# A change to a kernel

A Trainium2 kernel in raw Bass. Each change is traced through the code before it is run; then its result is given, and at the end why.

## The inputs

The reference program's inputs, by name, type and shape:

~~~text
x: float32 [8, 112, 512]
ctx_2048: float32 [8, 375, 512]
L0_xattn_q_w: float32 [512, 512]
L0_xattn_q_b: float32 [512]
L0_xattn_k_w: float32 [512, 512]
L0_xattn_k_b: float32 [512]
L0_xattn_v_w: float32 [512, 512]
L0_xattn_v_b: float32 [512]
L0_xattn_k_img_w: float32 [512, 512]
L0_xattn_k_img_b: float32 [512]
L0_xattn_v_img_w: float32 [512, 512]
L0_xattn_v_img_b: float32 [512]
L0_xattn_o_w: float32 [512, 512]
L0_xattn_o_b: float32 [512]
L0_xattn_norm_q_w: float32 [512]
L0_xattn_norm_k_w: float32 [512]
L0_xattn_norm_k_img_w: float32 [512]
L0_ffn_W1: float32 [8, 512, 1024]
L0_ffn_b1: float32 [8, 1024]
L0_ffn_W2: float32 [8, 1024, 1024]
L0_ffn_b2: float32 [8, 1024]
L0_ffn_W3: float32 [8, 1024, 512]
L0_ffn_b3: float32 [8, 512]
L0_ffn_Wg: float32 [512, 8]
L0_ffn_bg: float32 [8]
~~~

## The kernel

This version passes the check below. Parts that the changes do not touch are left out, as marked.

~~~python
from contextlib import ExitStack
import concourse.bass as bass
from concourse import mybir
F32 = mybir.dt.float32
F32R = mybir.dt.float32r
U32 = mybir.dt.uint32
I32 = mybir.dt.int32
ALU = mybir.AluOpType
ACT = mybir.ActivationFunctionType
AX = mybir.AxisListType
P = 128
B, L, D = 8, 112, 512
NC = D // P
NH, HD = 16, 32
IMG, KEYS = 257, 375
TXT = KEYS - IMG
IMGE = IMG + 1
KT = 3
TAIL = KEYS - 2 * P
TOK = L + KEYS
E, H = 8, 1024
T = B * L
BLOCK = 256
MAX_BLOCKS = (2 * T - E) // BLOCK + E
PIECE = 2048
PIECES = 8
LN_EPS, RMS_EPS = 1e-5, 1e-6
WQ, WKI, WK, WVI, WV, WO = range(6)
V_QB, V_KB, V_KIB, V_VB, V_VIB, V_NQ, V_NK, V_NKI = range(8)
# ... lines 30 to 41 left out
FIRST, LAST, DONE = 0, B - 1, B
def tile_use(name, b):
# ... lines 44 to 47 left out
    elif isinstance(b, int) and b == FIRST:
        g = len(SLOT) - 2 + before_o
    elif isinstance(b, int) and b >= LAST:
        g = 15 * LAST + 12 + {"v2": 0, "o": b - LAST + 1}[name]
# ... lines 52 to 58 stand in the diff
def cross_attention_moe(nc, x, ctxT, ctx_last, wT, vecs, o_b, wg, bg, experts, b12, b3, out):
    with ExitStack() as ctx:
        def sb(name, shape, dt=F32):
            return ctx.enter_context(nc.sbuf_tensor(name, shape, dt))
# ... lines 63 to 66 left out
        slots_d = nc.dram_tensor("slots_d", ((MAX_BLOCKS + 1) * BLOCK, D), F32).ap()
        x1_d = nc.dram_tensor("x1_d", (B, L, D), F32).ap()
        vlast_d = nc.dram_tensor("vlast_d", (B, D), F32).ap()
        w2 = sb("w2", [P, 12 * PIECE], F32R)
        c2 = sb("c2", [P, 3000], F32R)
        scr = sb("scr", [P, 14768])
        xn2 = sb("xn2", [P, B, D])
        xb, xn, xr, x1 = sb("xb", [P, D]), sb("xn", [P, D]), sb("xr", [P, D]), sb("x1", [P, D])
# ... lines 75 to 77 left out
        ident, ones = sb("ident", [P, P]), sb("ones", [P, P])
        upper, iota = sb("upper", [P, P]), sb("iota", [P, P])
        vec = sb("vec", [P, 8, NC])
        vbias, nq = sb("vbias", [P, NC]), sb("nq", [P, NC])
        obr = sb("obr", [P, D])
        wgs, bgr = sb("wgs", [P, NC, E]), sb("bgr", [P, E])
# ... lines 84 to 86 left out
        st2, mv2, ve2, rs2 = sb("st2", [P, 6]), sb("mv2", [P, 2]), sb("ve2", [P, 1]), sb("rs2", [P, 1])
        msb, rr = sb("msb", [P, 4]), sb("rr", [P, 4])
        nmax, sums, rsum = sb("nmax", [P, 4, 2]), sb("sums", [P, 4, 2]), sb("rsum", [P, 4, 2])
        xlT = sb("xlT", [P, NC, B])
        xl2 = sb("xl2", [P, 2, NC, B], F32R)
        vlast = x1[0:B, :]
        off = [0]
# ... lines 94 to 101 stand in the diff
        sqf = sq.rearrange("p c k -> p (c k)")
        ssum = sqf[:, 0:512]
        diag = sqf[:, 2 * TOK:2 * TOK + 512]
# ... lines 105 to 139 stand in the diff
        hL = [w2[:, (9 + 2 * i) * PIECE:(10 + 2 * i) * PIECE].rearrange("p (c n) -> p c n", c=8) for i in range(2)]
# ... lines 141 to 147 stand in the diff
        pvb = psum("pvb", [P, 512])
        hid = [tiles[:, 0, :], tiles[:, 1, :], tiles[:, 2, :], pvb[:, :]]
        xTb = scores
        yb = ptb
        S = {n: sem(n) for n in (
            "vec_in", "small_in", "aggr", "rows_done", "held", "experts_over", "wh_done", "wl_done", "xl_in", "xlh", "xll", "consts", "zeroed", "zero_stored",
            "vbias_done", "nq_done", "vlast_mm", "vlast_sb", "vlast_out",
            "x_in", "c_in", "ch_done", "cl_done", "xr_in", "xr_ob", "ln1_stats", "ln1_mv", "ln1_var", "ln1_rstd", "xn_done",
            "ln2_stats", "ln2_mv", "ln2_var", "ln2_rstd", "xn2_done", "xh_done", "xl_done",
# ... lines 157 to 163 stand in the diff
        tile_free = [sem(f"tile_free{i}") for i in range(3)]
        wraw_in = [sem(f"wraw_in{i}") for i in range(2)]
        raw_in = [sem(f"raw_in{i}") for i in range(4)]
        fin_in = [sem(f"fin_in{i}") for i in range(4)]
        x1_in = [sem(f"x1_in{i}") for i in range(4)]
        out_done = [sem(f"out_done{i}") for i in range(4)]
        def taken(eng, name, b):
            bank, cnt = tile_use(name, b)
            eng.wait_ge(tile_free[bank], cnt + 1)
# ... lines 173 to 181 left out
        fixed = lambda b, v: isinstance(b, int) and b == v
        has_prep = lambda b: not (fixed(b, LAST) or fixed(b, DONE))
        has_tail = lambda b: not (fixed(b, -1) or fixed(b, FIRST))
        has_heads = lambda b: not (fixed(b, -1) or fixed(b, DONE))
# ... lines 186 to 190 left out
        def _(sp):
# ... lines 192 to 202 left out
            def body(b, p):
                if has_prep(b):
                    if not isinstance(b, int) or b < LAST - 1:
                        sp.wait_ge(S["ch_done"], 2 * (b + 2))
                        sp.wait_ge(S["cl_done"], 2 * (b + 2))
                        sp.dma_start(cr, ctxT[bass.ds(b + 2, 1)].rearrange("a p c k -> (a p) c k")).then_inc(S["c_in"], 16)
                        sp.wait_ge(S["xn_done"], b + 2)
                        sp.dma_start(xb[0:L, :], x[bass.ds(b + 2, 1)].rearrange("a p d -> (a p) d")).then_inc(S["x_in"], 16)
                if fixed(b, -1):
                    sp.wait_ge(S["zeroed"], 1)
                    zero = xn2[:, :, :].rearrange("p b d -> p (b d)")
                    rows = slots_d.shape[0] // P
                    flat = slots_d.rearrange("(p r) d -> p (r d)", r=rows)
                    for r in range(0, rows, B):
                        n = min(B, rows - r) * D
                        sp.dma_start(flat[:, r * D:r * D + n], zero[:, 0:n]).then_inc(S["zero_stored"], 16)
                    sp.wait_ge(S["vlast_sb"], 1)
                    sp.dma_start(vlast_d, vlast).then_inc(S["vlast_out"], 16)
# ... lines 221 to 231 stand in the diff
            with sp.Fori(0, (B - 2) // 2 - 1) as i:
                body(2 * i + 1, 1)
                body(2 * i + 2, 0)
            body(LAST - 2, 1)
# ... lines 236 to 250 stand in the diff
                    e = sp.value_load(ebi[0:1, bass.ds(j + 1, 1)], min_val=0, max_val=E - 1)
                    sp.wait_ge(S["xT_ready"], j + 1)
                    sp.dma_start(xs, slots_d[bass.ds((j + 1) * BLOCK, BLOCK), :].rearrange("(t p) d -> p t d", p=P)).then_inc(S["xs_in"], 16)
                    for pc in range(PIECES):
                        sp.wait_ge(S["eh_done"], PIECES * j + pc + 5)
                        sp.wait_ge(S["el_done"], PIECES * j + pc + 5)
                        sp.dma_start(raw[pc % 4], experts[bass.ds(e, 1), pc].rearrange("a p n -> (a p) n")).then_inc(raw_in[pc % 4], 16)
                    sp.wait_ge(S["y_sb"], j + 1)
                    sp.dma_start(slots_d[bass.ds(j * BLOCK, BLOCK), :].rearrange("(t p) d -> p t d", p=P), ys).then_inc(S["y_out"], 16)
                    sp.wait_ge(S["y_out"], 16 * (j + 1))
                    sp.sem_inc(S["held"], 1)
            for slot in range(4):
                sp.wait_ge(raw_in[slot], 16 * 2 * (used + 1))
# ... lines 264 to 283 left out
        def _(pool):
# ... lines 285 to 296 left out
            def rstd(b_count, mv, ve, rs, tag):
                pool.wait_ge(S[tag + "_mv"], b_count)
                pool.tensor_tensor(ve[0:L, :], mv[0:L, 1:2], lneps[0:L, :], ALU.add).then_inc(S[tag + "_var"], 1)
                pool.wait_ge(S[tag + "_var"], b_count)
                pool.tensor_tensor(rs[0:L, :], ve[0:L, :], mhalf[0:L, 0:1], ALU.pow).then_inc(S[tag + "_rstd"], 1)
            def head_queries(b, p, c):
                pool.wait_ge(S["q_done"], b + 1)
                if not (fixed(b, 0) and c < 2):
                    pool.wait_ge(S["s_ready"], NH * b + 4 * (c - 1))
                pool.tensor_tensor(qz[:, c % 2, :, :], qn[:, p, c:c + 1, :].to_broadcast([P, 4, L]),
                                   rows_of[:, :].unsqueeze(2).to_broadcast([P, 4, L]), ALU.mult).then_inc(S["qz_done"], 1)
            def body(b, p):
                if has_heads(b):
                    head_queries(b, p, 1)
# ... lines 311 to 320 stand in the diff
                if has_heads(b):
                    head_queries(b, p, 3)
                if has_prep(b):
                    n = b + 1
                    pool.wait_ge(S["squares"], (NC + 2) * (n + 1))
                    pool.tensor_tensor(sq[:, 0:2, :], sq[:, 0:2, :], sq[:, 2:4, :], ALU.add).then_inc(S["sum_a"], 1)
                    pool.wait_ge(S["sum_a"], n + 1)
                    pool.tensor_tensor(sq[:, 0, :], sq[:, 0, :], sq[:, 1, :], ALU.add).then_inc(S["sum_b"], 1)
                    taken(pool, "ms", b)
                    pool.tensor_tensor(rr[:, :], msb[:, :], mhalf[:, :], ALU.pow).then_inc(S["r_done"], 1)
                    pool.wait_ge(S["r_done"], n + 1)
                    if fixed(b, -1):
                        pool.wait_ge(S["nq_done"], 3)
# ... lines 334 to 341 stand in the diff
                    pool.indirect_dma_start(
                        out=slots_d, out_offset=bass.IndirectOffsetOnAxis(ap=slotu[0:L, c, b:b + 1], axis=0),
                        in_=xn2[0:L, b, :], in_offset=None).then_inc(S["scattered"], 16)
            pool.wait_ge(S["experts_over"], 1)
            for b in range(B):
                if b >= 4:
                    pool.wait_ge(S["fin_b"], b - 3)
                for c in range(2):
                    pool.indirect_dma_start(
                        out=fin[b % 4][1 + c][0:L, :], out_offset=None, in_=slots_d,
                        in_offset=bass.IndirectOffsetOnAxis(ap=slotu[0:L, c, b:b + 1], axis=0)).then_inc(fin_in[b % 4], 16)
        @block.scalar
        def _(act):
# ... lines 355 to 362 left out
            act.activation(xl2[:, 0, :, :], xlT[:, :, :], ACT.Copy).then_inc(S["xlh"], 1)
            def stage(name, b, p):
# ... lines 365 to 367 left out
                bank, cnt = tile_use(name, b)
                if name == "xT":
                    act.wait_ge(tile_ready[bank], cnt + 1)
                    act.activation(xs2[:, 0, :, :], tiles[:, bank, 0:NC * L].rearrange("p (c q) -> p c q", c=NC),
                                   ACT.Copy).then_inc(S["xh_done"], 1)
                if name in ("v0", "v1", "v2"):
# ... lines 374 to 380 stand in the diff
                if name in ("qt", "kt"):
                    rows = L if name == "qt" else TXT
                    act.wait_ge(tile_ready[bank], cnt + 1)
                    act.activation(xn[0:rows, :], tiles[0:rows, bank, :], ACT.Copy).then_inc(tile_free[bank], 1)
# ... lines 385 to 394 stand in the diff
                act.activation(probs[0:L, s, 0:IMG], scores[0:L, h % 2, 0:IMG], ACT.Exp,
                               bias=nmax[0:L, s, 0:1], accum_out=sums[0:L, s, 0:1])
                act.activation(probs[0:L, s, IMG:KEYS], scores[0:L, h % 2, IMG:KEYS], ACT.Exp,
                               bias=nmax[0:L, s, 1:2], accum_out=sums[0:L, s, 1:2]).then_inc(S["exp_done"], 1)
            def take_transposed(b, h):
                act.wait_ge(S["t_ready"], NH * b + h + 1)
                if not (fixed(b, 0) and h < 8):
                    act.wait_ge(S["pv_ready"], NC * b + h // 4 - 1)
                act.activation(probT[:, h % 8, :, :], ptb[:, h % 2, 0:KT * L].rearrange("p (t q) -> p t q", t=KT),
                               ACT.Copy).then_inc(S["pt_done"], 1)
# ... lines 405 to 410 stand in the diff
                        split_ctx(act, b + 2, 0)
                    if fixed(b, -1) and h in WEIGHTS_AT:
                        split_weights(WEIGHTS_AT[h])
                    if h == 2 and has_tail(b):
# ... lines 415 to 422 left out
                    if h in (6, 10, 14) and has_heads(b):
                        take_attended(b, (h - 6) // 4)
                    for name in STAGE_AT[h]:
                        if has(name, b):
# ... lines 427 to 457 stand in the diff
            with act.Fori(0, MAX_BLOCKS) as j:
                with act.If(j < used):
                    e = act.value_load(ebi[0:1, bass.ds(j, 1)], min_val=0, max_val=E - 1)
                    for pc in range(PIECES):
                        if pc < 6:
# ... lines 463 to 468 left out
                        if pc < 6:
                            act.wait_ge(S["hid_ready"], 16 * j + CHUNKS[pc][-1] + 1)
# ... lines 471 to 476 left out
        def _(dve):
# ... lines 478 to 489 left out
                dve.tensor_tensor(cL[:, :, PARTS[i]], cr[:, :, PARTS[i]], cH[:, :, PARTS[i]].bitcast(F32), ALU.subtract).then_inc(S["cl_done"], 1)
# ... lines 491 to 495 left out
            def ln_apply(count, dst, src, mv, rs, tag, done):
                dve.wait_ge(S[tag + "_rstd"], count)
                dve.tensor_scalar(dst, src[0:L, :], mv[0:L, 0:1], rs[0:L, 0:1], ALU.subtract, ALU.mult).then_inc(S[done], 1)
            def split_weights(i):
                dve.wait_ge(S["wh_done"], i + 1)
                dve.tensor_tensor(wL(ORDER[i]), raw_w[i % 2], wH(ORDER[i]).bitcast(F32), ALU.subtract).then_inc(S["wl_done"], 1)
# ... lines 502 to 505 left out
            ln_stats(1, xb, st1, mv1, "ln1")
            split_weights(1)
            ln_apply(1, xn[0:L, :], xb, mv1, rs1, "ln1", "xn_done")
# ... lines 509 to 515 stand in the diff
            def stage(name, b, p):
                n = b + 1
                bank, cnt = tile_use(name, b)
                tile = tiles[:, bank, :]
                if name in ("v0", "v1", "v2", "qt", "kt"):
                    return
                if name == "o":
                    dve.wait_ge(tile_ready[bank], cnt + 1)
                    dve.wait_ge(S["xr_ob"], b)
                    dve.tensor_tensor(x1[0:L, :], tile[0:L, :], xr[0:L, :], ALU.add).then_inc(tile_free[bank], 1)
                    return
                if name == "rb":
                    dve.wait_ge(tile_ready[bank], cnt + 1)
# ... lines 529 to 534 left out
                if name == "xT":
                    dve.wait_ge(S["xh_done"], n + 1)
                    dve.tensor_tensor(xs2[:, 1, :, :], tile[:, 0:NC * L].rearrange("p (c q) -> p c q", c=NC),
                                      xs2[:, 0, :, :].bitcast(F32), ALU.subtract).then_inc(tile_free[bank], 1)
                    return
                dve.wait_ge(tile_ready[bank], cnt + 1)
                if name == "q":
                    dve.tensor_tensor(qn[:, 1 - p, :, :], tile[:, 0:NC * L].rearrange("p (c q) -> p c q", c=NC),
                                      vec[:, V_QB, :].unsqueeze(2).to_broadcast([P, NC, L]), ALU.add).then_inc(tile_free[bank], 1)
# ... lines 544 to 554 stand in the diff
                dve.tensor_reduce(nmax[0:L, h % 4, 1:2], scores[0:L, h % 2, IMG:KEYS], AX.X, ALU.max, negate=True).then_inc(S["max_done"], 1)
            def normalise(b, h):
                s = h % 4
                dve.wait_ge(S["exp_done"], NH * b + h + 1)
                dve.reciprocal(rsum[0:L, s, :], sums[0:L, s, :]).then_inc(S["rsum_done"], 1)
                dve.wait_ge(S["rsum_done"], NH * b + h + 1)
                dve.tensor_scalar(probs[0:L, s, 0:IMG], probs[0:L, s, 0:IMG], rsum[0:L, s, 0:1], None, ALU.mult)
                dve.tensor_scalar(probs[0:L, s, IMG:KEYS], probs[0:L, s, IMG:KEYS], rsum[0:L, s, 1:2], None,
                                  ALU.mult).then_inc(S["p_ready"], 1)
            def attended_low(b, g):
# ... lines 565 to 570 stand in the diff
                        split_weights(WEIGHTS_AT[h])
                    if fixed(b, -1) and h == 15:
                        dve.wait_ge(S["wl_done"], 6)
                        dve.memset(probs[:, :, KEYS:KT * P], 0.0)
                    if has_heads(b):
# ... lines 576 to 583 left out
                    if h in KEYS_AT and (has_prep if h == 15 else has_heads)(b):
                        c, step = KEYS_AT[h]
                        bank = tile_use("rb", b + step)[0]
                        normalise_keys(tiles[:, bank, :], p if step else 1 - p, c)
                        if c == NC - 1:
                            dve.wait_ge(S["k_done"], NC * (b + 1))
                            dve.sem_inc(tile_free[bank], 1)
# ... lines 591 to 597 left out
                    if h == 3 and has_prep(b) and not fixed(b, -1):
                        ln_apply(b + 2, xn[0:L, :], xb, mv1, rs1, "ln1", "xn_done")
                    if h == 5 and has_tail(b):
                        dve.wait_ge(tile_free[tile_use("o", b)[0]], tile_use("o", b)[1] + 1)
                        ln_stats(b, x1, st2, mv2, "ln2")
# ... lines 603 to 617 stand in the diff
                steps[0] += 1
                ins.then_inc(S["route"], 1)
# ... lines 620 to 629 stand in the diff
            after(dve.tensor_reduce(sm[0:L, :], ex[0:L], AX.X, ALU.add))
            after(dve.reciprocal(rc[0:L, :], sm[0:L, :]))
            after(dve.tensor_tensor(gw[0:L], ex[0:L], bc(rc[0:L, :].unsqueeze(2), full), ALU.mult))
            for b in range(B):
                last = dve.max(top[0:L, b, :], gw[0:L, b, :])
# ... lines 635 to 637 left out
            after(last)
            after(dve.tensor_copy(tif[0:L], topi[0:L, :, :]))
            dve.tensor_copy(topw[0:L, 0, :], top[0:L, :, 0])
            dve.tensor_copy(topw[0:L, 1, :], top[0:L, :, 1])
            number = bc(iota[0:L, 0:E].unsqueeze(1), full)
# ... lines 643 to 684 stand in the diff
            with dve.Fori(0, MAX_BLOCKS) as j:
                with dve.If(j < used):
                    e = dve.value_load(ebi[0:1, bass.ds(j, 1)], min_val=0, max_val=E - 1)
                    for pc in range(PIECES):
                        if pc < 6:
                            for m in CHUNKS[pc]:
# ... lines 691 to 694 left out
                                dve.tensor_tensor(hL[lay][:, c, :], gel[:, m % 4, :], hH[lay][:, c, :].bitcast(F32),
                                                  ALU.subtract).then_inc(S["hl_done"], 1)
# ... lines 697 to 709 left out
        def _(pe):
# ... lines 711 to 714 left out
            def stage(name, lo, hi, b, p):
                n = b + 1
                bank, cnt = tile_use(name, b)
# ... lines 718 to 720 left out
                if name in ("xT", "q", "kx"):
# ... lines 722 to 725 left out
                    rows = TXT if name == "kx" else L
                    for c in range(NC):
                        mm = pe.transpose(tile[:, c * rows:(c + 1) * rows], xn[0:rows, c * P:(c + 1) * P], ident[0:rows, 0:rows])
                elif name in ("qt", "kt"):
# ... lines 730 to 732 left out
                    rows = L if name == "qt" else TXT
                    for c in range(lo, hi):
# ... lines 735 to 740 left out
                        mm = pe.matmul(tile[0:rows, :], vl, wh[:, c, :], start=False, stop=(c == NC - 1))
                elif name[0] == "k":
# ... lines 743 to 746 left out
                    for c in range(lo, hi):
                        mm = three(tile[:, 0:IMGE], wh[:, c, o * P:(o + 1) * P], wl[:, c, o * P:(o + 1) * P],
                                   cH[:, c, 0:IMGE], cL[:, c, 0:IMGE], c == 0, c == NC - 1)
                elif name[0] == "v":
                    t = int(name[1])
                    rows = P if t < 2 else TAIL
                    wh, wl = wv(WVI if t < 2 else WV)
                    for c in range(lo, hi):
# ... lines 755 to 757 left out
                        mm = pe.matmul(tile[0:rows, :], cl, wh[:, c, :], start=False, stop=(c == NC - 1))
                elif name == "ms":
                    pe.wait_ge(S["sum_b"], n + 1)
                    for t in range(4):
                        mm = pe.matmul(tile[:, t:t + 1], ssum[:, t * P:(t + 1) * P], ones[:, 0:1], start=True, stop=True)
                elif name == "rb":
                    pe.wait_ge(S["diag_done"], n + 1)
                    mm = pe.matmul(tile[:, :], ones[:, :], diag, start=True, stop=True)
                elif name == "o":
                    if lo == 0:
                        pe.wait_ge(S["al_done"], NC * b)
                    wh, wl = wv(WO)
                    for c in range(lo, hi):
                        pe.matmul(tile[0:L, :], a2[:, 0, c, :], wh[:, c, :], start=(c == 0), stop=False)
                        pe.matmul(tile[0:L, :], a2[:, 0, c, :], wl[:, c, :], start=False, stop=False)
                        mm = pe.matmul(tile[0:L, :], a2[:, 1, c, :], wh[:, c, :], start=False, stop=(c == NC - 1))
                if hi == GROUPS[name]:
                    mm.then_inc(tile_ready[bank], 1)
            def score(b, p, h):
                if h % 4 == 0:
                    pe.wait_ge(S["qz_done"], NC * b + h // 4 + 1)
# ... lines 779 to 785 stand in the diff
                    pe.wait_ge(S["pt_done"], NH * b + h - 1)
                for t in range(KT):
                    mm = pe.transpose(ptb[:, h % 2, t * L:(t + 1) * L], probs[0:L, h % 4, t * P:(t + 1) * P], ident[0:L, 0:L])
                mm.then_inc(S["t_ready"], 1)
            def attend(b, p, g):
                pe.wait_ge(S["pt_done"], NH * b + 4 * g + 4)
# ... lines 792 to 802 stand in the diff
                if fixed(b, -1):
                    pe.wait_ge(S["nq_done"], 3)
                    pe.wait_ge(S["wl_done"], 1)
                for h in range(NH):
                    if has_heads(b):
# ... lines 808 to 815 left out
                    if h in (6, 10, 14) and has_heads(b):
                        attend(b, p, (h - 6) // 4)
                    for name, lo, hi in FILL[h]:
                        if has(name, b):
# ... lines 820 to 825 stand in the diff
                    wh, wl = wv(WVI)
                    for c in range(NC):
                        pe.matmul(pvb[0:B, :], xl2[:, 0, c, :], wh[:, c, :], start=(c == 0), stop=False)
                        pe.matmul(pvb[0:B, :], xl2[:, 0, c, :], wl[:, c, :], start=False, stop=False)
                        mm = pe.matmul(pvb[0:B, :], xl2[:, 1, c, :], wh[:, c, :], start=False, stop=(c == NC - 1))
# ... lines 831 to 858 stand in the diff
                pe.wait_ge(S["xTl_done"], j)
                for c in range(NC):
                    for t in range(2):
                        mm = pe.transpose(xTb[:, c // 2, (c % 2) * BLOCK + t * P:(c % 2) * BLOCK + (t + 1) * P],
                                          xs[:, t, c * P:(c + 1) * P], ident[:, :])
                mm.then_inc(S["xT_ready"], 1)
            turn(0)
            used = pe.value_load(ebi[0:1, MAX_BLOCKS + 1:MAX_BLOCKS + 2], min_val=1, max_val=MAX_BLOCKS)
            with pe.Fori(0, MAX_BLOCKS) as j:
                with pe.If(j < used):
                    pe.wait_ge(S["xTl_done"], j + 1)
                    for pc in range(PIECES):
                        pe.wait_ge(S["el_done"], PIECES * j + pc + 1)
                        slot = pc % 4
                        if pc < 6:
# ... lines 874 to 877 left out
                            for i in range(per):
                                m = 4 * pc + i if pc < 2 else 8 + 2 * (pc - 2) + i
                                pe.wait_ge(S["gel_done"], 16 * j + m + 1)
                                for c in range(K):
                                    if pc == 2 and i == 0:
                                        pe.wait_ge(S["hl_done"], 16 * j + c + 5)
                                    mm = three(hid[m % 4][:, 0:BLOCK], wh[:, c, i * P:(i + 1) * P], wl[:, c, i * P:(i + 1) * P],
                                               vh[:, c, :], vl[:, c, :], c == 0, c == K - 1)
                                mm.then_inc(S["hid_ready"], 1)
                        else:
# ... lines 888 to 891 left out
                            for i in range(4):
                                f = 4 * (pc - 6) + i
                                pe.wait_ge(S["hl_done"], 16 * j + 8 + f + 5)
                                for t in range(2):
# ... lines 896 to 898 left out
                                    mm = pe.matmul(yb[:, t, :], h_lo, wh[:, i, :], start=False, stop=(f == 7))
# ... lines 900 to 940 left out
~~~

## The check

Each version is built for the chip and then run in the instruction-level simulator with its race detector on. The run must end, and the outputs must be finite and agree with the reference within bounds. A version can fail by a data race, a semaphore race, a deadlock, NaN or inf, wrong values, a read of memory that it has not written, or a refusal by the build. The simulator fills memory that was never written with NaN and refuses most reads of bytes that still belong to an earlier tile.

## Change 1, to the kernel above

~~~diff
--- before.py
+++ after.py
@@ -52,7 +52,7 @@
     else:
         return i % 3, 5 * b + 4 + i // 3
     return g % 3, g // 3
-AFTER = 15 * LAST + 15
+FULL = -(-T // BLOCK)
 PARTS = (slice(0, 2 * P), slice(2 * P, KEYS))
 ROWS = (MAX_BLOCKS + 1) * BLOCK // P
 ZERO_STORES = -(-ROWS // B)
@@ -94,8 +94,11 @@
         def part(n):
             off[0] += n
             return scr[:, off[0] - n:off[0]]
-        kn = part(2 * NC * KEYS).rearrange("p (b c k) -> p b c k", b=2, c=NC)
-        vn = part(2 * KT * D).rearrange("p (b t d) -> p b t d", b=2, t=KT)
+        kn, vn = [None, None], [None, None]
+        for i in (1, 0):
+            even_at = off[0]
+            kn[i] = part(NC * KEYS).rearrange("p (c k) -> p c k", c=NC)
+            vn[i] = part(KT * D).rearrange("p (t d) -> p t d", t=KT)
         cr = part(NC * KEYS).rearrange("p (c k) -> p c k", c=NC)
         sq = part(NC * TOK).rearrange("p (c k) -> p c k", c=NC)
         qz = part(2 * 4 * L).rearrange("p (c j q) -> p c j q", c=2, j=4)
@@ -105,35 +108,39 @@
         probs_at = off[0]
         probs = part(4 * KT * P).rearrange("p (s k) -> p s k", s=4)
         probT = part(8 * KT * L).rearrange("p (s t q) -> p s t q", s=8, t=KT)
+        lg = part(64).rearrange("p (b e) -> p b e", b=B)
         assert off[0] <= 14768
+        xt = xr[:, 0:NC * L].rearrange("p (c q) -> p c q", c=NC)
         raw_w = [scr[:, probs_at + i * PIECE:probs_at + (i + 1) * PIECE] for i in range(2)]
         wH = lambda m: w2[:, 2 * m * PIECE:(2 * m + 1) * PIECE]
         wL = lambda m: w2[:, (2 * m + 1) * PIECE:(2 * m + 2) * PIECE]
         wv = lambda m: (wH(m).rearrange("p (c o) -> p c o", c=NC), wL(m).rearrange("p (c o) -> p c o", c=NC))
         cH = c2[:, 0:1500].rearrange("p (c k) -> p c k", c=NC)
         cL = c2[:, 1500:3000].rearrange("p (c k) -> p c k", c=NC)
-        lg, ex, gw = (scr[:, 64 * i:64 * i + 64].rearrange("p (b e) -> p b e", b=B) for i in range(3))
+        ex, gw = (scr[:, 64 * i:64 * i + 64].rearrange("p (b e) -> p b e", b=B) for i in range(1, 3))
         mx, sm, rc = (scr[:, 192 + 8 * i:200 + 8 * i] for i in range(3))
         top = scr[:, 256:320].rearrange("p (b e) -> p b e", b=B)
         tif, sel1, sel2, msk, slotm, tmp1, tmp2 = (
             scr[:, 320 + 64 * i:384 + 64 * i].rearrange("p (b e) -> p b e", b=B) for i in range(7))
-        pre = scr[:, 768:840].rearrange("p (b e) -> p b e", b=B + 1)
+        notbelow = scr[:, 768:768 + E * E].rearrange("p (a b) -> p a b", a=E)
+        upto = scr[:, 1056:1056 + E * E].rearrange("p (a b) -> p a b", a=E)
+        begun = scr[:, 1120:1120 + E * FULL].rearrange("p (a b) -> p a b", a=E)
+        multiples, count = scr[:, 1200:1200 + FULL], scr[:, 1208:1208 + E]
         nblk, ends, base = scr[:, 840:848], scr[:, 848:856], scr[:, 856:864]
         slotf = scr[:, 864:880].rearrange("p (c b) -> p c b", c=2)
         cmpb = scr[:, 896:896 + 16 * E].rearrange("p (j e) -> p j e", e=E)
         ebf = scr[:, 1024:1040]
-        xt = scr[:, 1056:1056 + 2 * NC * L].rearrange("p (s c q) -> p s c q", s=2, c=NC)
         topi = sb("topi", [P, B, E], U32)
         slotu = sb("slotu", [P, 2, B], U32)
         topw = sb("topw", [P, 2, B])
         rows_of = sb("rows_of", [P, 4])
         ebi = sb("ebi", [1, 16], I32)
-        off[0] = 2048
+        off[0] = even_at
         raw = [part(PIECE) for _ in range(4)]
         xs = part(2 * D).rearrange("p (t d) -> p t d", t=2)
         ys = part(2 * D).rearrange("p (t d) -> p t d", t=2)
         gel = part(4 * BLOCK).rearrange("p (s n) -> p s n", s=4)
-        assert off[0] <= 14768
+        assert even_at + 3 * PIECE <= probs_at - 2 * 4 * L and off[0] <= 14768 - 128
         EH = [w2[:, i * PIECE:(i + 1) * PIECE] for i in range(4)]
         EL = [w2[:, (4 + i) * PIECE:(5 + i) * PIECE] for i in range(4)]
         hH = [w2[:, (8 + 2 * i) * PIECE:(9 + 2 * i) * PIECE].rearrange("p (c n) -> p c n", c=8) for i in range(2)]
@@ -141,7 +148,7 @@
         xTH = c2[:, 0:1024].rearrange("p (c n) -> p c n", c=NC)
         xTL = c2[:, 1024:2048].rearrange("p (c n) -> p c n", c=NC)
         b3s = xn2
-        fin = [[scr[:, 2048 + (3 * s + i) * D:2048 + (3 * s + i + 1) * D] for i in range(3)] for s in range(4)]
+        fin = [[scr[:, even_at + (3 * s + i) * D:even_at + (3 * s + i + 1) * D] for i in range(3)] for s in range(4)]
         tiles = psum("tiles", [P, 3, 512])
         scores = psum("scores", [P, 2, 512])
         ptb = psum("ptb", [P, 2, 512])
@@ -157,7 +164,7 @@
             "squares", "sum_a", "sum_b", "r_done", "diag_done", "q_done", "k_done", "qz_done",
             "vrow_in", "s_ready", "max_done", "exp_done", "rsum_done", "p_ready", "t_ready", "pt_done",
             "pv_ready", "ah_done", "al_done", "x1_stored",
-            "xt_done", "gate_ready", "route", "g_exp", "rank_ready", "slots_done", "scattered", "b3_in",
+            "xg_done", "gate_in", "lg_done", "xt_done", "gate_ready", "route", "g_exp", "rank_ready", "slotu_done", "slots_done", "scattered", "b3_in",
             "eh_done", "el_done", "y_piece", "hid_ready", "gel_done", "hh_done", "hl_done",
             "xs_in", "xT_ready", "xTh_done", "xTl_done", "y_sb", "y_out", "fin_a", "fin_b")}
         tile_ready = [sem(f"tile_ready{i}") for i in range(3)]
@@ -221,11 +228,19 @@
                     sp.wait_ge(S["vlast_out"], 16)
                 if has_heads(b):
                     taken(sp, "v2", b)
-                    sp.dma_start(vn[0:1, p, KT - 1, :], vlast_d[bass.ds(b, 1), :]).then_inc(S["vrow_in"], 16)
+                    sp.dma_start(vn[p][0:1, KT - 1, :], vlast_d[bass.ds(b, 1), :]).then_inc(S["vrow_in"], 16)
                 if has_tail(b):
                     taken(sp, "o", b)
                     sp.dma_start(x1_d[bass.ds(b - 1, 1)].rearrange("a p d -> (a p) d"), x1[0:L, :]).then_inc(S["x1_stored"], 16)
+                if fixed(b, LAST):
+                    sp.wait_ge(S["pv_ready"], NC * LAST)
+                    sp.wait_ge(S["cl_done"], 2 * B)
+                    sp.wait_ge(S["k_done"], NC * B)
+                    for pc in range(3):
+                        sp.dma_start(raw[pc], experts[0, pc]).then_inc(raw_in[pc], 16)
                 if has_heads(b):
+                    if has_tail(b):
+                        sp.wait_ge(S["gate_ready"], b)
                     sp.dma_start(xr[0:L, :], x[bass.ds(b, 1)].rearrange("a p d -> (a p) d")).then_inc(S["xr_in"], 16)
             body(-1, 1)
             body(FIRST, 0)
@@ -236,15 +251,15 @@
             body(LAST - 1, 0)
             body(LAST, 1)
             body(DONE, 0)
-            sp.wait_ge(S["scattered"], 16 * 2 * B)
-            sp.dma_start(b3s[:, :, :].rearrange("p e d -> p (e d)"), b3.rearrange("(a e) d -> a (e d)", a=1).partition_broadcast(P)).then_inc(S["b3_in"], 16)
-            sp.dma_start(xs, slots_d[0:BLOCK, :].rearrange("(t p) d -> p t d", p=P)).then_inc(S["xs_in"], 16)
-            e0 = sp.value_load(ebi[0:1, 0:1], min_val=0, max_val=E - 1)
-            for pc in range(PIECES):
+            sp.wait_ge(S["pv_ready"], NC * B)
+            for pc in range(3, PIECES):
                 if pc >= 4:
                     sp.wait_ge(S["eh_done"], pc - 3)
                     sp.wait_ge(S["el_done"], pc - 3)
-                sp.dma_start(raw[pc % 4], experts[bass.ds(e0, 1), pc].rearrange("a p n -> (a p) n")).then_inc(raw_in[pc % 4], 16)
+                sp.dma_start(raw[pc % 4], experts[0, pc]).then_inc(raw_in[pc % 4], 16)
+            sp.wait_ge(S["scattered"], 16 * 2 * B)
+            sp.dma_start(xs, slots_d[0:BLOCK, :].rearrange("(t p) d -> p t d", p=P)).then_inc(S["xs_in"], 16)
+            sp.dma_start(b3s[:, :, :].rearrange("p e d -> p (e d)"), b3.rearrange("(a e) d -> a (e d)", a=1).partition_broadcast(P)).then_inc(S["b3_in"], 16)
             used = sp.value_load(ebi[0:1, MAX_BLOCKS + 1:MAX_BLOCKS + 2], min_val=1, max_val=MAX_BLOCKS)
             with sp.Fori(0, MAX_BLOCKS) as j:
                 with sp.If(j < used):
@@ -311,10 +326,6 @@
                 if has_prep(b):
                     rstd(b + 2, mv1, ve1, rs1, "ln1")
                 if has_heads(b):
-                    if fixed(b, FIRST):
-                        pool.wait_ge(S["small_in"], 64)
-                    pool.wait_ge(S["xr_in"], 16 * (b + 1))
-                    pool.tensor_tensor(xr[0:L, :], xr[0:L, :], obr[0:L, :], ALU.add).then_inc(S["xr_ob"], 1)
                     head_queries(b, p, 2)
                 if has_tail(b):
                     rstd(b, mv2, ve2, rs2, "ln2")
@@ -334,8 +345,13 @@
                     pool.tensor_tensor(diag.rearrange("p (t n) -> p t n", t=4), ident[:, :].unsqueeze(1).to_broadcast([P, 4, P]),
                                        rr[:, :].unsqueeze(2).to_broadcast([P, 4, P]), ALU.mult).then_inc(S["diag_done"], 1)
                     head_queries(b + 1, 1 - p, 0)
+                if has_heads(b):
+                    if fixed(b, FIRST):
+                        pool.wait_ge(S["small_in"], 64)
+                    pool.wait_ge(S["xr_in"], 16 * (b + 1))
+                    pool.tensor_tensor(xr[0:L, :], xr[0:L, :], obr[0:L, :], ALU.add).then_inc(S["xr_ob"], 1)
             bodies(pool, body)
-            pool.wait_ge(S["slots_done"], 1)
+            pool.wait_ge(S["slotu_done"], 1)
             pool.wait_ge(S["zero_stored"], 16 * ZERO_STORES)
             for c in range(2):
                 for b in range(B):
@@ -374,7 +390,7 @@
                     t = int(name[1])
                     rows = P if t < 2 else TAIL
                     act.wait_ge(tile_ready[bank], cnt + 1)
-                    act.activation(vn[0:rows, p if t == 2 else 1 - p, t, :], tiles[0:rows, bank, :], ACT.Copy).then_inc(tile_free[bank], 1)
+                    act.activation(vn[p if t == 2 else 1 - p][0:rows, t, :], tiles[0:rows, bank, :], ACT.Copy).then_inc(tile_free[bank], 1)
                 if name == "q":
                     taken(act, "q", b)
                     act.activation(sq[:, :, 0:L], qn[:, 1 - p, :, :], ACT.Square).then_inc(S["squares"], 1)
@@ -385,10 +401,10 @@
                 if name in ("k0", "k1", "k2", "k3"):
                     taken(act, name, b)
                     c = int(name[1])
-                    act.activation(sq[:, c, L:L + IMG], kn[:, 1 - p, c, 0:IMG], ACT.Square).then_inc(S["squares"], 1)
+                    act.activation(sq[:, c, L:L + IMG], kn[1 - p][:, c, 0:IMG], ACT.Square).then_inc(S["squares"], 1)
                 if name == "kx":
                     taken(act, "kx", b)
-                    act.activation(sq[:, :, L + IMG:TOK], kn[:, 1 - p, :, IMG:KEYS], ACT.Square).then_inc(S["squares"], 1)
+                    act.activation(sq[:, :, L + IMG:TOK], kn[1 - p][:, :, IMG:KEYS], ACT.Square).then_inc(S["squares"], 1)
             def weigh(b, p, h):
                 s = h % 4
                 act.wait_ge(S["max_done"], NH * b + h + 1)
@@ -405,6 +421,9 @@
             def take_attended(b, g):
                 act.wait_ge(S["pv_ready"], NC * b + g + 1)
                 act.activation(a2[:, 0, g, :], pvb[:, 0:L], ACT.Identity, bias=vbias[:, g:g + 1]).then_inc(S["ah_done"], 1)
+            def convert(use, slot):
+                act.wait_ge(raw_in[slot], 16 * (use + 1))
+                act.activation(EH[slot], raw[slot], ACT.Copy).then_inc(S["eh_done"], 1)
             def body(b, p):
                 for h in range(NH):
                     if h == 0 and has_prep(b) and not fixed(b, -1):
@@ -427,31 +446,24 @@
                             stage(name, b, p)
                     if h == 1 and has_prep(b) and not fixed(b, -1):
                         split_ctx(act, b + 2, 1)
+                    if h == 9 and has_tail(b):
+                        act.wait_ge(S["gate_in"], b)
+                        act.activation(xt, pvb[:, 0:NC * L].rearrange("p (c q) -> p c q", c=NC), ACT.Copy).then_inc(S["xt_done"], 1)
+                    if fixed(b, LAST) and h in (8, 10, 12):
+                        convert(0, (h - 8) // 2)
                     if fixed(b, -1) and h == 15:
                         act.wait_ge(S["vlast_mm"], 1)
                         act.activation(vlast, pvb[0:B, :], ACT.Copy).then_inc(S["vlast_sb"], 1)
                         act.wait_ge(S["vbias_done"], 1)
             bodies(act, body)
-            for b in range(B):
-                g = AFTER + b
-                act.wait_ge(tile_ready[g % 3], g // 3 + 1)
-                if b >= 2:
-                    act.wait_ge(S["gate_ready"], b - 1)
-                act.activation(xt[:, b % 2, :, :], tiles[:, g % 3, 0:NC * L].rearrange("p (c q) -> p c q", c=NC),
-                               ACT.Copy).then_inc(tile_free[g % 3], 1)
             act.wait_ge(S["route"], 3)
             act.activation(ex[0:L], lg[0:L], ACT.Exp).then_inc(S["g_exp"], 1)
-            act.wait_ge(S["slots_done"], 1)
-            e = act.value_load(ebi[0:1, 0:1], min_val=0, max_val=E - 1)
-            def convert(use, slot):
-                act.wait_ge(raw_in[slot], 16 * (use + 1))
-                act.activation(EH[slot], raw[slot], ACT.Copy).then_inc(S["eh_done"], 1)
             def split_input(j):
                 act.wait_ge(S["xT_ready"], j + 1)
                 act.activation(xTH, xTb[:, :, :].rearrange("p b (c n) -> p (b c) n", n=BLOCK), ACT.Copy).then_inc(S["xTh_done"], 1)
             act.sem_inc(S["gel_done"], 4)
-            for pc in range(4):
-                convert(0, pc)
+            convert(0, 3)
+            act.wait_ge(S["slots_done"], 1)
             split_input(0)
             act.wait_ge(S["small_in"], 64)
             used = act.value_load(ebi[0:1, MAX_BLOCKS + 1:MAX_BLOCKS + 2], min_val=1, max_val=MAX_BLOCKS)
@@ -509,7 +521,7 @@
             dve.wait_ge(S["xlh"], 1)
             dve.tensor_tensor(xl2[:, 1, :, :], xlT[:, :, :], xl2[:, 0, :, :].bitcast(F32), ALU.subtract).then_inc(S["xll"], 1)
             def normalise_keys(tile, p, c):
-                k = kn[:, p, c, :]
+                k = kn[p][:, c, :]
                 dve.scalar_tensor_tensor(k[:, 0:IMG], k[:, 0:IMG], vec[:, V_NKI, c:c + 1], tile[:, L:L + IMG], ALU.mult, ALU.mult)
                 dve.scalar_tensor_tensor(k[:, IMG:KEYS], k[:, IMG:KEYS], vec[:, V_NK, c:c + 1], tile[:, L + IMG:TOK],
                                          ALU.mult, ALU.mult).then_inc(S["k_done"], 1)
@@ -544,11 +556,11 @@
                 elif name == "ms":
                     dve.tensor_scalar(msb[:, :], tile[:, 0:4], 1.0 / D, RMS_EPS, ALU.mult, ALU.add).then_inc(tile_free[bank], 1)
                 elif name == "kx":
-                    dve.tensor_tensor(kn[:, 1 - p, :, IMG:KEYS], tile[:, 0:NC * TXT].rearrange("p (c k) -> p c k", c=NC),
+                    dve.tensor_tensor(kn[1 - p][:, :, IMG:KEYS], tile[:, 0:NC * TXT].rearrange("p (c k) -> p c k", c=NC),
                                       vec[:, V_KB, :].unsqueeze(2).to_broadcast([P, NC, TXT]), ALU.add).then_inc(tile_free[bank], 1)
                 else:
                     c = int(name[1])
-                    dve.tensor_scalar(kn[:, 1 - p, c, 0:IMG], tile[:, 0:IMG], vec[:, V_KIB, c:c + 1], None, ALU.add).then_inc(tile_free[bank], 1)
+                    dve.tensor_scalar(kn[1 - p][:, c, 0:IMG], tile[:, 0:IMG], vec[:, V_KIB, c:c + 1], None, ALU.add).then_inc(tile_free[bank], 1)
             def maxima(b, h):
                 dve.wait_ge(S["s_ready"], NH * b + h + 1)
                 dve.tensor_reduce(nmax[0:L, h % 4, 0:1], scores[0:L, h % 2, 0:IMG], AX.X, ALU.max, negate=True)
@@ -565,6 +577,9 @@
                 dve.wait_ge(S["ah_done"], NC * b + g + 1)
                 dve.scalar_tensor_tensor(a2[:, 1, g, :], pvb[:, 0:L], vbias[:, g:g + 1], a2[:, 0, g, :].bitcast(F32),
                                          ALU.add, ALU.subtract).then_inc(S["al_done"], 1)
+            def convert(q, slot):
+                dve.wait_ge(S["eh_done"], q + 1)
+                dve.tensor_tensor(EL[slot], raw[slot], EH[slot].bitcast(F32), ALU.subtract).then_inc(S["el_done"], 1)
             def body(b, p):
                 for h in range(NH):
                     if fixed(b, -1) and h in WEIGHTS_AT:
@@ -603,15 +618,24 @@
                     for name in STAGE_AT[h]:
                         if has(name, b):
                             stage(name, b, p)
-                    if h == 7 and has_tail(b):
+                    if h == 6 and has_tail(b):
                         if fixed(b, LAST) or fixed(b, DONE):
                             dst = xn2[0:L, b - 1, :]
                         else:
                             dst = xn2[0:L, bass.ds(b - 1, 1), :].rearrange("p a d -> p (a d)")
                             dve.wait_ge(S["zero_stored"], 16 * ZERO_STORES)
                         ln_apply(b, dst, x1, mv2, rs2, "ln2", "xn2_done")
-                    if h == NH - 1 and has_tail(b):
+                    if h == 7 and has_tail(b):
                         dve.wait_ge(S["x1_stored"], 16 * b)
+                        dve.tensor_scalar(x1[0:L, :], x1[0:L, :], mv2[0:L, 0:1], rs2[0:L, 0:1], ALU.subtract, ALU.mult).then_inc(S["xg_done"], 1)
+                    if h == 12 and has_tail(b):
+                        dve.wait_ge(S["gate_ready"], b)
+                        dst = lg[0:L, b - 1:b, :] if fixed(b, LAST) or fixed(b, DONE) else lg[0:L, bass.ds(b - 1, 1), :]
+                        dve.tensor_tensor(dst, pvb[0:L, 0:E].unsqueeze(1), bgr[0:L, :].unsqueeze(1), ALU.add).then_inc(S["lg_done"], 1)
+                    if h == 0 and fixed(b, FIRST):
+                        dve.wait_ge(S["small_in"], 64)
+                    if fixed(b, LAST) and h in (8, 10, 12):
+                        convert((h - 8) // 2, (h - 8) // 2)
             bodies(dve, body)
             steps = [0]
             def after(ins):
@@ -620,10 +644,10 @@
                 dve.wait_ge(S["route"], steps[0])
             bc = lambda ap, shape: ap.to_broadcast(shape)
             full = [L, B, E]
-            dve.wait_ge(S["gate_ready"], B)
-            dve.wait_ge(S["small_in"], 64)
-            after(dve.tensor_tensor(lg[0:L], scores[0:L, 0, 0:B * E].rearrange("p (b e) -> p b e", b=B),
-                                    bc(bgr[0:L, :].unsqueeze(1), full), ALU.add))
+            number8 = iota[:, 0:E]
+            dve.tensor_tensor(notbelow, bc(number8.unsqueeze(2), [P, E, E]), bc(number8.unsqueeze(1), [P, E, E]), ALU.is_ge)
+            after(dve.tensor_scalar(multiples, iota[:, 0:FULL], float(BLOCK), None, ALU.mult))
+            dve.wait_ge(S["lg_done"], B)
             after(dve.tensor_reduce(mx[0:L, :], lg[0:L], AX.X, ALU.max))
             after(dve.tensor_tensor(lg[0:L], lg[0:L], bc(mx[0:L, :].unsqueeze(2), full), ALU.subtract))
             dve.wait_ge(S["g_exp"], 1)
@@ -643,42 +667,31 @@
             dve.tensor_tensor(sel1[0:L], bc(tif[0:L, :, 0:1], full), number, ALU.is_equal)
             after(dve.tensor_tensor(sel2[0:L], bc(tif[0:L, :, 1:2], full), number, ALU.is_equal))
             after(dve.tensor_tensor(msk[0:L], sel1[0:L], sel2[0:L], ALU.add))
-            mask_made = steps[0]
             dve.wait_ge(S["rank_ready"], 1)
-            after(dve.memset(pre[:, 0, :], 0.0))
-            totals = ptb[:, 0, 0:B * E].rearrange("p (b e) -> p b e", b=B)
-            for b in range(B):
-                after(dve.tensor_tensor(pre[:, b + 1, :], totals[:, b, :], pre[:, b, :], ALU.add))
-            count = pre[:, B, :]
-            after(dve.tensor_scalar(nblk, count, 0.0, None, ALU.is_gt))
-            for k in range(1, -(-T // BLOCK)):
-                after(dve.scalar_tensor_tensor(nblk, count, float(k * BLOCK), nblk, ALU.is_gt, ALU.add))
-            after(dve.tensor_copy(ends, nblk))
-            for k in range(1, E):
-                after(dve.tensor_tensor(ends[:, k:k + 1], ends[:, k:k + 1], ends[:, k - 1:k], ALU.add))
+            after(dve.tensor_reduce(count, ptb[:, 0, 0:B * E].rearrange("p (b e) -> p e b", b=B), AX.X, ALU.add))
+            after(dve.tensor_tensor(begun, bc(count.unsqueeze(2), [P, E, FULL]), bc(multiples.unsqueeze(1), [P, E, FULL]), ALU.is_gt))
+            after(dve.tensor_reduce(nblk, begun, AX.X, ALU.add))
+            after(dve.tensor_scalar(nblk[:, 0:1], nblk[:, 0:1], 1.0, None, ALU.max))
+            after(dve.tensor_tensor(upto, notbelow, bc(nblk.unsqueeze(1), [P, E, E]), ALU.mult))
+            after(dve.tensor_reduce(ends, upto, AX.X, ALU.add))
             after(dve.tensor_tensor(base, ends, nblk, ALU.subtract))
             after(dve.tensor_scalar(base, base, float(BLOCK), None, ALU.mult))
-            after(dve.tensor_tensor(slotm[0:L], scores[0:L, 1, 0:B * E].rearrange("p (b e) -> p b e", b=B), pre[0:L, 0:B, :], ALU.add))
-            after(dve.tensor_tensor(slotm[0:L], slotm[0:L], bc(base[0:L, :].unsqueeze(1), full), ALU.add))
+            after(dve.tensor_tensor(slotm[0:L], scores[0:L, 1, 0:B * E].rearrange("p (b e) -> p b e", b=B), bc(base[0:L, :].unsqueeze(1), full), ALU.add))
             dve.tensor_tensor(tmp1[0:L], slotm[0:L], sel1[0:L], ALU.mult)
             after(dve.tensor_tensor(tmp2[0:L], slotm[0:L], sel2[0:L], ALU.mult))
             dve.tensor_reduce(slotf[0:L, 0, :], tmp1[0:L], AX.X, ALU.add)
             after(dve.tensor_reduce(slotf[0:L, 1, :], tmp2[0:L], AX.X, ALU.add))
-            dve.tensor_copy(slotu[0:L, :, :], slotf[0:L])
+            dve.tensor_copy(slotu[0:L, :, :], slotf[0:L]).then_inc(S["slotu_done"], 1)
             after(dve.tensor_tensor(cmpb[0:1], bc(ends[0:1, :].unsqueeze(1), [1, 16, E]), bc(iota[0:1, 0:16].unsqueeze(2), [1, 16, E]), ALU.is_le))
             after(dve.tensor_reduce(ebf[0:1, :], cmpb[0:1], AX.X, ALU.add))
             after(dve.tensor_scalar(ebf[0:1, :], ebf[0:1, :], float(E - 1), None, ALU.min))
             after(dve.tensor_copy(ebf[0:1, MAX_BLOCKS + 1:MAX_BLOCKS + 2], ends[0:1, E - 1:E]))
             dve.tensor_copy(ebi[0:1, :], ebf[0:1, :]).then_inc(S["slots_done"], 1)
-            def convert(q, slot):
-                dve.wait_ge(S["eh_done"], q + 1)
-                dve.tensor_tensor(EL[slot], raw[slot], EH[slot].bitcast(F32), ALU.subtract).then_inc(S["el_done"], 1)
             def split_input(j):
                 dve.wait_ge(S["xTh_done"], j + 1)
                 dve.tensor_tensor(xTL, xTb[:, :, :].rearrange("p b (c n) -> p (b c) n", n=BLOCK), xTH.bitcast(F32), ALU.subtract).then_inc(S["xTl_done"], 1)
             dve.memset(gel[:, :, :], 0.0).then_inc(S["hl_done"], 4)
-            for pc in range(4):
-                convert(pc, pc)
+            convert(3, 3)
             split_input(0)
             dve.wait_ge(S["b3_in"], 16)
             used = dve.value_load(ebi[0:1, MAX_BLOCKS + 1:MAX_BLOCKS + 2], min_val=1, max_val=MAX_BLOCKS)
@@ -779,7 +792,7 @@
                     pe.wait_ge(S["k_done"], NC * b + h // 4 + 1)
                 if not (fixed(b, 0) and h < 2):
                     pe.wait_ge(S["exp_done"], NH * b + h - 1)
-                pe.matmul(scores[0:L, h % 2, 0:KEYS], qz[:, (h // 4) % 2, h % 4, :], kn[:, p, h // 4, :], start=True, stop=True).then_inc(S["s_ready"], 1)
+                pe.matmul(scores[0:L, h % 2, 0:KEYS], qz[:, (h // 4) % 2, h % 4, :], kn[p][:, h // 4, :], start=True, stop=True).then_inc(S["s_ready"], 1)
             def transpose(b, h):
                 pe.wait_ge(S["p_ready"], NH * b + h + 1)
                 if not (fixed(b, 0) and h < 2):
@@ -792,11 +805,13 @@
                 if g == 0:
                     pe.wait_ge(S["vrow_in"], 16 * (b + 1))
                 pe.wait_ge(S["al_done"], NC * b + g)
+                if g in (1, 2) and has_tail(b):
+                    pe.wait_ge(S[("xt_done", "lg_done")[g - 1]], b)
                 for t in range(KT):
                     rows = P if t < 2 else TAIL
                     for i in range(4):
                         h = 4 * g + i
-                        mm = pe.matmul(pvb[HD * i:HD * i + HD, 0:L], vn[0:rows, p, t, HD * h:HD * h + HD],
+                        mm = pe.matmul(pvb[HD * i:HD * i + HD, 0:L], vn[p][0:rows, t, HD * h:HD * h + HD],
                                        probT[0:rows, h % 8, t, :], start=(t == 0), stop=(t == KT - 1))
                 mm.then_inc(S["pv_ready"], 1)
             def body(b, p):
@@ -820,6 +835,20 @@
                             if fixed(b, -1) and lo == 0 and name in ("qt", "kt", "v0"):
                                 pe.wait_ge(S["wl_done"], 2 + ("qt", "kt", "v0").index(name))
                             stage(name, lo, hi, b, p)
+                    if h == 8 and has_tail(b):
+                        pe.wait_ge(S["xg_done"], b)
+                        pe.wait_ge(S["al_done"], NC * b + has_heads(b))
+                        for c in range(NC):
+                            mm = pe.transpose(pvb[:, c * L:(c + 1) * L], x1[0:L, c * P:(c + 1) * P], ident[0:L, 0:L])
+                        mm.then_inc(S["gate_in"], 1)
+                    if h == 11 and has_tail(b):
+                        pe.wait_ge(S["xt_done"], b)
+                        pe.wait_ge(S["al_done"], NC * b + 2 * has_heads(b))
+                        for c in range(NC):
+                            mm = pe.matmul(pvb[0:L, 0:E], xt[:, c, :], wgs[:, c, :], start=(c == 0), stop=(c == NC - 1))
+                        mm.then_inc(S["gate_ready"], 1)
+                    if h == 0 and fixed(b, FIRST):
+                        pe.wait_ge(S["small_in"], 64)
                 if fixed(b, -1):
                     pe.wait_ge(S["xll"], 1)
                     pe.wait_ge(S["wl_done"], 6)
@@ -831,28 +860,13 @@
                     mm.then_inc(S["vlast_mm"], 1)
                     pe.wait_ge(S["vlast_sb"], 1)
             bodies(pe, body)
-            pe.wait_ge(S["small_in"], 64)
-            def gate_in(b):
-                g = AFTER + b
-                pe.wait_ge(S["xn2_done"], b + 1)
-                pe.wait_ge(tile_free[g % 3], g // 3)
-                for c in range(NC):
-                    mm = pe.transpose(tiles[:, g % 3, c * L:(c + 1) * L], xn2[0:L, b, c * P:(c + 1) * P], ident[0:L, 0:L])
-                mm.then_inc(tile_ready[g % 3], 1)
-            def gate(b):
-                g = AFTER + b
-                pe.wait_ge(tile_free[g % 3], g // 3 + 1)
-                for c in range(NC):
-                    mm = pe.matmul(scores[0:L, 0, b * E:(b + 1) * E], xt[:, b % 2, c, :], wgs[:, c, :], start=(c == 0), stop=(c == NC - 1))
-                mm.then_inc(S["gate_ready"], 1)
-            gate_in(0)
-            for b in range(B):
-                if b + 1 < B:
-                    gate_in(b + 1)
-                gate(b)
             pe.wait_ge(S["route"], 11)
-            pe.matmul(scores[0:L, 1, 0:B * E], upper[0:L, 0:L], msk[0:L].rearrange("p b e -> p (b e)"), start=True, stop=True)
-            pe.matmul(ptb[:, 0, 0:B * E], ones[0:L, :], msk[0:L].rearrange("p b e -> p (b e)"), start=True, stop=True).then_inc(S["rank_ready"], 1)
+            mask = msk[0:L].rearrange("p b e -> p (b e)")
+            pe.matmul(scores[0:L, 1, 0:B * E], upper[0:L, 0:L], mask, start=True, stop=False)
+            for b in range(B - 1):
+                pe.matmul(scores[0:L, 1, (b + 1) * E:B * E].rearrange("p (b e) -> p b e", e=E), ones[0:L, 0:L],
+                          msk[0:L, b:b + 1, :].to_broadcast([L, B - 1 - b, E]), start=False, stop=(b == B - 2))
+            pe.matmul(ptb[:, 0, 0:B * E], ones[0:L, :], mask, start=True, stop=True).then_inc(S["rank_ready"], 1)
             pe.wait_ge(S["slots_done"], 1)
             def turn(j):
                 pe.wait_ge(S["xs_in"], 16 * (j + 1))
~~~

### Trace

1. Hunks in order.
   - `AFTER` goes and `FULL` = ceil(896/256) = 4 comes.
   - `kn` and `vn` become per-parity lists, and `lg` moves to its own slot.
   - `xt` aliases `xr`. The routing scratch is re-laid, and `raw` and `fin` start at `even_at`.
   - New semaphores are `xg_done`, `gate_in`, `lg_done` and `slotu_done`.
   - SP prefetches expert 0 pieces 0..2 at LAST, pieces 3..7 after the bodies, and gates the `xr` load on `gate_ready`.
   - Pool's `xr` add moves to the end of the body, and the scatter waits for `slotu_done`.
   - ACT and DVE convert three pieces inside LAST.
   - The gate runs per batch in `pvb`: PE at h=8 and h=11, ACT at h=9, DVE at h=7 and h=12.
   - Ranks accumulate on PE, and the block counts are vectorised.

2. Space in `scr`, in words.
   - `kn[1]` is 0..1500 and `vn[1]` 1500..3036, so `even_at` = 3036.
   - `kn[0]` ends at 4536, `vn[0]` at 6072, `cr` at 7572, `sq` (4·487) at 9520 and `qz` at 10416 = `probs_at`.
   - `probs` ends at 11952, `probT` at 14640 and `lg` at 14704, within 14768.
   - `raw` is 3036..11228, `xs` ends at 12252, `ys` at 13276 and `gel` at 14300.
   - The asserts read 9180 <= 9520 and 14300 <= 14640. Both hold.
   - `raw_w` ends at 14512, below `lg`.

3. Routing scratch. `notbelow` is 768..832, `nblk`/`ends`/`base` 840..864, `slotf` to 880, `cmpb` 896..1024, `ebf` to 1040, `upto` 1056..1120, `begun` 1120..1152, `multiples` 1200..1204 and `count` 1208..1216. None overlap. All lie in `kn[1]`, which PE finished reading before DVE left body DONE.

4. Does the prefetch overwrite live data? `raw[0..2]` is 3036..9180: `kn[0]`, `vn[0]`, `cr` and most of `sq`. LAST has p=1 and uses `kn[1]` and `vn[1]`.
   - `pv_ready >= 28` ends every read of `vn[0]`, and of `kn[0]` through the scores.
   - `cl_done >= 16` ends `cr`.
   - `diag` (8546..9058) is last read by the rb matmul for batch 7, and `k_done >= 32` comes after that.
   - `qz` starts at 9520, above the prefetch.
   
   `raw[3]` (9180..11228) reaches `qz` and `probs`, but waits for `pv_ready >= 32`.

5. Conversions in LAST write `EH[0..2]` = w2 pieces 0..2 (WQ, WKI high) and `EL[0..2]` = pieces 4..6 (WK, WVI high). LAST has no prep, so only v2 (WV, pieces 8, 9) and o (WO, 10, 11) still multiply. The earlier readers precede the waits in step 4, and ACT or DVE has already consumed their tiles. Nothing live is hit.

6. Can that prefetch deadlock? ACT at h=8 waits for `raw_in[0]`, SP waits for `k_done` 32, and DVE gives it with the fourth key chunk. `KEYS_AT` is left out. The rb tile's bank is freed by the same chunk (`if c == NC - 1`), and with 15 tiles a body over 3 banks, the third tile after rb needs that bank, which is early in a body that has prep. That puts the chunk before h=8. SP's preceding waits (v2, o taken) are also early, and its later wait for `gate_ready` 7 stands after the three DMAs.

7. `pvb` sharing, middle body b=3.
   - Attend g=0 runs at h=6. At h=8 PE waits for `xg_done` 3 and `al_done` 13, then transposes into columns 0..448, within 512.
   - ACT at h=9 copies after `gate_in` 3. Attend g=1 waits for `xt_done` 3.
   - At h=11 PE waits for `al_done` 14 and writes [0:112, 0:8]. DVE at h=12 waits for `gate_ready` 3. Attend g=2 waits for `lg_done` 3.
   
   In DONE `has_heads` is False, so the wait is `al_done` 32. In b=1 the counts are 5, 1 and 6. Every writer and reader of the bank is separated, so no conflict arises, and the copy reads only written words.

8. Do these waits form a ring? DVE h=7 needs `x1_stored`. SP stores once v2 and o are free, both early tiles, after `xn_done` b+2 given at DVE h=3. PE h=8 needs DVE h=7, ACT h=9 needs PE h=8, PE h=10 needs ACT h=9 and DVE h=12 needs PE h=11. Each goes forward in h. The score and `attended_low` placements are left out, so small lags cannot be checked.

9. LN2 moves to h=6. Pool reaches `rstd(b, mv2...)` after `head_queries(b, p, 2)`, which waits for `s_ready` 16b+4, that is scores 0..3. It also waits for `ln2_mv` from DVE h=5. Nothing there waits for DVE h=6.

10. `x1` and `xr` reuse. The in-place scale follows the xn2 read on DVE and the store's completion. The next o write follows DVE's `gate_ready` wait. `xt` covers `xr` columns 0..448 on all partitions: ACT's write comes after DVE's o read through `xg_done` and `gate_in`, and the next `xr` load waits for `gate_ready` b. Pool adds `obr` after `xr_in` 16(b+1), and o in body b+1 waits for `xr_ob` b+1. The chain is closed.

11. Routing counts. `multiples`, `mx` and the subtract give route 3, as the three steps before did, so ACT's 3 and PE's 11 keep their places. `bgr` and `wgs` are covered by the `small_in` waits in FIRST.

12. Values. `begun` compares with 0, 256, 512, 768, and a count is at most 896, so the sum is the ceiling. `upto` sums nblk[b] for b <= a, which is `ends`. With nblk[0] at least 1, block 0 is expert 0, matching `experts[0, pc]`. The worst case with expert 0 empty is 1 + (1785//256 + 7) = 14 = MAX_BLOCKS. The broadcast matmuls add batch b's totals to batches b+1..7. One start=True covers all 64 columns, so the rest accumulate; the PSUM page says has_written bits make such writes add, and `last_mm` has no effect.

13. Pool no longer waits for `slots_done`; does SP read `ebi` too early? `scattered` implies only `slotu_done`. SP has also waited for `el_done` 4 at pc=7, and `convert(3, 3)` is on DVE behind the `ebi` copy, in a strict FIFO queue. ACT and PE wait for `slots_done`, and DVE reads after `b3_in`, which is loaded after `el_done` 4. The order holds through DVE.

14. End of SP: pc=7 needs `eh_done` 4. ACT's `convert(0, 3)` needs `raw_in[3]`, issued at pc=3, and `g_exp`, which SP does not feed. DVE reaches `convert(3, 3)` without SP. There is no cycle.

15. Weighing: no fault is established. The riskiest new access is the prefetch into `raw[0..2]` during LAST, closed by `pv_ready`, `cl_done` and `k_done`. Remaining risk lies in the hidden slot tables (a stall) and in SP's indirect ordering on `ebi`. The forecast is a pass.

Verdict before the run: it passes the check (chance of passing: 77 in 100).

### Result

The version passed the check.

## Why change 1 passed

A near version failed with a data race:

~~~text
PsumBankConflict: PSUM bank conflict (core 0): PE WRITE(scores) and the earlier Activation READ(scores) both use PSUM bank 3, partitions 0-31, and nothing orders them: the earlier instruction is Activation instruction #119 and engine PE is only synchronized with Activation instructions through #117.
Prior Instruction I-994 : ACT Activation out=[dt.float32@scr_set+10673:[[14768, 112], [1, 118]], dt.float32@sums_set+1:[[8, 112], [1, 1]]] in=[dt.float32@scores_set+257:[[1024, 112], [1, 118]], dt.float32@nmax_set+1:[[8, 112], [1, 1]], 1, 0] func=ActivationFunctionType.Exp  update:S[exp_done]++1
[cut]
~~~

From that version to this one (the hunks that bear on the fault; 4 others are left out):

~~~diff
--- before.py
+++ after.py
@@ -447,8 +447,7 @@
                     if h == 1 and has_prep(b) and not fixed(b, -1):
                         split_ctx(act, b + 2, 1)
-                    if h == 10 and has_tail(b):
+                    if h == 9 and has_tail(b):
                         act.wait_ge(S["gate_in"], b)
-                        act.activation(xt[:, 0:3, :], pvb[:, L:4 * L].rearrange("p (c q) -> p c q", c=3), ACT.Copy)
-                        act.activation(xt[:, 3, :], scores[:, 0, KEYS + 1:KEYS + 1 + L], ACT.Copy).then_inc(S["xt_done"], 1)
+                        act.activation(xt, pvb[:, 0:NC * L].rearrange("p (c q) -> p c q", c=NC), ACT.Copy).then_inc(S["xt_done"], 1)
                     if fixed(b, LAST) and h in (8, 10, 12):
                         convert(0, (h - 8) // 2)
@@ -806,4 +806,6 @@
                     pe.wait_ge(S["vrow_in"], 16 * (b + 1))
                 pe.wait_ge(S["al_done"], NC * b + g)
+                if g in (1, 2) and has_tail(b):
+                    pe.wait_ge(S[("xt_done", "lg_done")[g - 1]], b)
                 for t in range(KT):
                     rows = P if t < 2 else TAIL
@@ -834,14 +836,15 @@
                                 pe.wait_ge(S["wl_done"], 2 + ("qt", "kt", "v0").index(name))
                             stage(name, lo, hi, b, p)
-                    if h == 9 and has_tail(b):
+                    if h == 8 and has_tail(b):
                         pe.wait_ge(S["xg_done"], b)
+                        pe.wait_ge(S["al_done"], NC * b + has_heads(b))
                         for c in range(NC):
-                            dst = pvb[:, (c + 1) * L:(c + 2) * L] if c < 3 else scores[:, 0, KEYS + 1:KEYS + 1 + L]
-                            mm = pe.transpose(dst, x1[0:L, c * P:(c + 1) * P], ident[0:L, 0:L])
+                            mm = pe.transpose(pvb[:, c * L:(c + 1) * L], x1[0:L, c * P:(c + 1) * P], ident[0:L, 0:L])
                         mm.then_inc(S["gate_in"], 1)
                     if h == 11 and has_tail(b):
                         pe.wait_ge(S["xt_done"], b)
+                        pe.wait_ge(S["al_done"], NC * b + 2 * has_heads(b))
                         for c in range(NC):
-                            mm = pe.matmul(pvb[0:L, 4 * L:4 * L + E], xt[:, c, :], wgs[:, c, :], start=(c == 0), stop=(c == NC - 1))
+                            mm = pe.matmul(pvb[0:L, 0:E], xt[:, c, :], wgs[:, c, :], start=(c == 0), stop=(c == NC - 1))
                         mm.then_inc(S["gate_ready"], 1)
                     if h == 0 and fixed(b, FIRST):
~~~

The gate now borrows `pvb` in the middle of the attend groups, and that sharing could most easily have broken.

- Before the transposes, PE waits for `xg_done` and `al_done` at `NC * b + has_heads(b)`, so group 0 has been read.
- The gate matmul waits for `xt_done` and `al_done` at `NC * b + 2 * has_heads(b)`.
- Attend groups 1 and 2 wait for `("xt_done", "lg_done")[g - 1]`.

These waits, with `attend`'s own wait for `al_done` at `NC * b + g`, are all in the code and order each attend and gate write to the bank behind its last reader.

The near version put the fourth chunk in `scores[:, 0, KEYS + 1:KEYS + 1 + L]`, which are free columns of a bank that ACT's Exp still reads. The message names bank 3, and its offset `scr_set+10673` is 10416 + 257: probs slot 0, the second half of a head divisible by 4. The head is likely head 8 and the write likely the transpose at h == 9. The score rule only covers `exp_done` up to head h-2, so head 7, and `xg_done` does not cover the Exp of head 8. The message and the PSUM page agree that the bank decides, not the columns. Now all four chunks go to `pvb[:, c * L:(c + 1) * L]`.

On a chip. No chip run of this version is shown, and a pass in the simulator leaves that open.

The trace in hindsight. The forecast was right. Step 7 decided it: its values for b=3 (13, 14, 3) and b=1 (5, 1, 6) recount correctly. Step 14 is false in saying that ACT's `convert(0, 3)` "needs `raw_in[3]`, issued at pc=3, and `g_exp`": ACT increments `g_exp` itself, and the wait in front is `route` 3, so still no cycle. Step 15 ranked the prefetch as riskiest, while the near version broke at the gate's PSUM bank. Steps 6 and 8 rested on left-out tables and call positions. The pass settles in the simulator their doubts about a stall, and step 15's doubt about SP reading `ebi` behind `el_done`, an order that step 13 had traced through DVE.

To carry over. When small matmuls or transposes are slipped into a PSUM bank used by a running pipeline, list every reader of that bank, whatever its columns, and find the wait that orders the new write behind it and the next old write behind the new reader.
